# A change to a kernel

A Trainium2 kernel in raw Bass. Each change is traced through the code before it is run; then its result is given, and at the end why.

## The inputs

From the reference program:

~~~python
kernel_name = 'mk_flamingo_gated_d2_seqx_r4_84d505'
~~~

The reference program's inputs, by name, type and shape:

~~~text
x: float32 [2, 512, 1024]
ctx_4096: float32 [2, 1024, 1024]
g_xattn: float32 [2]
g_ffn: float32 [2]
L0_xattn_x1_scale: float32 [1]
L0_xattn_x1_zp: float32 [1]
L0_xattn_x2_scale: float32 [1]
L0_xattn_x2_zp: float32 [1]
L0_ffn_W_base: float32 [1024, 1024]
L0_ffn_b_base: float32 [1024]
L0_ffn_enc0: float32 [32, 1024]
L0_ffn_enc1: float32 [8, 1024]
L0_ffn_coefs0: float32 [3, 1024, 32]
L0_ffn_coefs1: float32 [3, 1024, 8]
L0_ffn_mask0: bool [3, 1024, 32]
L0_ffn_mask1: bool [3, 1024, 8]
L1_xattn_Wq: float32 [1536, 1024]
L1_xattn_Wk: float32 [384, 1024]
L1_xattn_Wv: float32 [384, 1024]
L1_xattn_Wo: float32 [1024, 1536]
L1_ffn_router_weight: float32 [64, 1024]
L1_ffn_router_bias: float32 [64]
L1_ffn_expert_bias: float32 [64, 1024]
~~~

## The kernel

This version passes the check below. Parts that the changes do not touch are left out, as marked.

~~~python
from contextlib import ExitStack
import concourse.bass as bass
from concourse import mybir
from concourse.alu_op_type import AluOpType as ALU
ACT = mybir.ActivationFunctionType
F32 = mybir.dt.float32
F16 = mybir.dt.float16
U8 = mybir.dt.uint8
I32 = mybir.dt.int32
AX = mybir.AxisListType.X
P = 128
D = 1024
NC = D // P
B, QL, CTX = 2, 512, 1024
NT = B * QL // P
TPB = QL // P
SL = CTX + QL
NS = SL // P
KV, G, HD = 4, 4, 96
KVD = KV * HD
QG = G * HD
NJ = QG // P
VW = 2 * HD
E, R = 3, 40
R2, RK = 64, 104
NE, TOP = 64, 8
# ... lines 27 to 34 left out
NSB = SL // 512
TS = B * KV
UPS = TPB * G
NU = TS * UPS
PT = 4
HSLAB = 2 * NC * P
HI, LO = 0, 1
def flamingo(nc, x_d, ctx_d, ctx_t_d, par_d, ident_d, wk_d, wv_d, wq_d, wo_d, wb_d, bb_d, ft_d,
             coef_d, mask_d, enc_d, rw_d, rb_d, eb_d, out_d):
    with ExitStack() as ctx:
# ... lines 45 to 79 left out
        o_tok = view(region_c, 8192 + PT * SL, 2 * QG, F32).rearrange("p (r n) -> p r n", r=2)
# ... lines 81 to 86 left out
        o_t = view(region_q, 13824, 2 * 2 * QG).rearrange("p (r h j q) -> p r h j q", r=2, h=2, j=NJ)
# ... lines 88 to 106 left out
        ident = sb("ident", [P, P], F32)
# ... lines 108 to 114 left out
        mv = sb("mv", [P, 2], F32)
        var_c = sb("var_c", [P, 4 * NT], F32)
        nmean = sb("nmean", [P, 4 * NT], F32)
        rstd = sb("rstd", [P, 4 * NT], F32)
        nmr = sb("nmr", [P, 4 * NT], F32)
        mhalf = sb("mhalf", [P, 1], F32)
# ... lines 121 to 158 left out
        bn_step, bn_go, ln_var, ln_pow, ln_ok = sem("bn_step"), sem("bn_go"), sem("ln_var"), sem("ln_pow"), sem("ln_ok")
# ... lines 160 to 179 left out
        sc_ready, max_ok, e32_ok, exp_ok, plo_ok, pv_ok = (
            sem(n) for n in ("sc_ready", "max_ok", "e32_ok", "exp_ok", "plo_ok", "pv_ok"))
        pt_hi_ld = [sem(f"pt_hi_ld{r}") for r in range(PT)]
        pt_lo_ld = [sem(f"pt_lo_ld{r}") for r in range(PT)]
        inv_ok, part_ok, o_ok = sem("inv_ok"), sem("part_ok"), sem("o_ok")
        o_hi_ok, o_lo_ok, wo_ready, wo_free = (sem(n) for n in ("o_hi_ok", "o_lo_ok", "wo_ready", "wo_free"))
# ... lines 186 to 188 left out
        lt_ready, lt_hi, lt_lo = sem("lt_ready"), sem("lt_hi"), sem("lt_lo")
# ... lines 190 to 196 left out
        def cols(t, start, n):
            return t[:, bass.ds(start, n)]
# ... lines 199 to 205 left out
        def bank(i, n=512, m=P):
            return ps[0:m, i, 0:n]
# ... lines 208 to 211 left out
        def split_passes(a, b):
            return ((a(HI), b(HI)), (a(HI), b(LO)), (a(LO), b(HI)))
# ... lines 214 to 217 left out
        LN1, LN2, LN3, LN4 = 0, NT, 2 * NT, 3 * NT
# ... lines 219 to 228 left out
        LAST = NU - UPS
        STATS4 = {-2: 0, 0: 1, 3: 2, 7: 3, 11: 4, 15: 5}
# ... lines 231 to 254 left out
        def o_at(m):
            return (m - 7) // 4 if m >= 7 and m % 4 == 3 else None
# ... lines 257 to 260 left out
        def _(sp):
# ... lines 262 to 311 left out
            sp.dma_start(ident[:, :], ident_d).then_inc(id_ld, 16)
# ... lines 313 to 413 left out
            def turn_o(k):
                if k >= 2:
                    sp.wait_ge(wo_ready, 2 * k - 2)
                for h, ready in ((HI, o_hi_ok), (LO, o_lo_ok)):
                    sp.wait_ge(ready, k + 1)
                    sp.dma_start_transpose(o_t[:, k % 2, h, :, :], o_cast[:, h, :]).then_inc(o_ld[k % 2], 16)
            def turn4(i):
                for h, ready in ((HI, y4_hi), (LO, y4_lo)):
# ... lines 422 to 427 left out
            for m in range(NU):
                t, u = m // UPS, m % UPS
                if o_at(m) is not None and m < NU - 1:
                    turn_o(o_at(m))
                if m - LAST in LOW4:
                    turn4(LOW4[m - LAST])
                if m >= PT:
                    sp.wait_ge(pv_ok, m - PT + 1)
                sp.wait_ge(exp_ok, m + 1)
# ... lines 437 to 451 left out
                if q_end(m) is not None:
                    if t > 0 and q_end(m) == 0:
                        sp.wait_ge(sc_ready, UPS * t)
                    load_q(t + 1, q_end(m))
                if t % 2 == 0 and u in WQ_LOAD and t < TS - 2:
                    load_wq(t // 2 + 1, WQ_LOAD[u])
                if t % 2 == 1 and u in WO_LOAD and t < TS - 1:
# ... lines 459 to 465 stand in the diff
            for i in range(3, NT):
                store(i)
            sp.wait_ge(out_st, 16 * NT)
        @block.tensor
        def _(pe):
            def passes(out, pairs, first, last):
                for n, (a, b) in enumerate(pairs):
                    ins = nc.tensor.matmul(out, a, b, start=first and n == 0, stop=last and n == len(pairs) - 1)
                return ins
            def by_tile(out):
                return out.rearrange("p (t k) -> p t k", t=TPB)
            def project_k(t, chunk_wait, x_of, shape=lambda out: out):
                if t > 0:
                    pe.wait_ge(k_lo_ok, NJ * t)
                for c in range(NC):
                    chunk_wait(c)
                    for j in range(NJ):
                        ins = passes(shape(bank(j)), split_passes(lambda h: wk[:, h, c, j * P:(j + 1) * P],
                                                                  lambda h: x_of(c, h)), c == 0, c == NC - 1)
                        if c == NC - 1:
                            ins.then_inc(k_ready, 1)
            def key_terms(chunks, hw, hx, first=False, last=False):
                for c in chunks:
                    for j in range(NJ):
                        ins = nc.tensor.matmul(bank(j), wk[:, hw, c, j * P:(j + 1) * P], ctx_t[:, 0, c, hx, :],
                                               start=first, stop=last and c == chunks[-1])
                        if last and c == chunks[-1]:
                            ins.then_inc(k_ready, 1)
            def first_keys():
# ... lines 495 to 498 left out
                key_terms((0,), LO, HI)
                pe.wait_ge(c0_lo, 1)
                key_terms((0,), HI, LO)
                for s in range(RING):
# ... lines 503 to 507 left out
                    key_terms(chunks, LO, HI)
                    pe.wait_ge(c_split, s + 1)
                    key_terms(chunks, HI, LO, last=s == RING - 1)
            def project_v(t, tt, tile_of, chunk_wait=lambda c: None):
                if t > 0 or tt > 1:
                    pe.wait_ge(v_lo_ok, 4 * t + max(0, tt - 1))
                for c in range(NC):
                    chunk_wait(c)
                    ins = passes(bank(3 + tt % 2, KVD), split_passes(lambda h: tile_of(c, h), lambda h: wv[:, h, c, :]),
                                 c == 0, c == NC - 1)
                ins.then_inc(v_ready, 1)
# ... lines 519 to 533 left out
            def fourier(chunks):
                for c in chunks:
                    pe.wait_ge(ld[c % RING], 16 * (CY_F + c // RING + 1))
                    table = stage[:, c % RING, :].bitcast(F16).rearrange("p (h n) -> p h n", h=2)
                    for half in range(2):
# ... lines 539 to 541 left out
                        ins = nc.tensor.matmul(bank(half, 512, R), w_hl[:, c, 0:R], table[:, LO, hs],
                                               start=False, stop=c == NC - 1, skip_group_check=True)
                    ins.then_inc(f_used, 1)
# ... lines 545 to 578 left out
            def cross(i):
# ... lines 580 to 587 left out
                for half in range(2):
                    for c in range(NC):
                        ins = nc.tensor.matmul(bank(2 * ((i + 1) % 2) + half), cols(ln_t, i * HSLAB + c * P, P),
                                               cols(q2, (i // TPB * NC + c) * D + half * 512, 512),
                                               start=c == 0, stop=c == NC - 1)
                    ins.then_inc(xa_ready, 1)
            def ffn_half(i, half):
# ... lines 595 to 598 left out
                for c in range(NC):
                    ins = passes(bank(4 + half),
# ... lines 601 to 603 left out
                ins.then_inc(ff_ready, 1)
# ... lines 605 to 630 left out
            def value_product(at, tt):
                pe.wait_ge(v_lo_ok, 5 * 4 + tt - 1 if tt < 2 else 5 * 4 + tt)
                for c in range(NC):
                    ins = passes(bank(at, KVD), split_passes(lambda h: latent(TPB + tt)(c, h), lambda h: wv[:, h, c, :]),
                                 c == 0, c == NC - 1)
                ins.then_inc(v_ready, 1)
# ... lines 637 to 643 left out
            def q_product(at, b, j, part):
                for c, n, a, x in q_parts(b, j):
                    if part is not None and c // (NC // 2) != part:
                        continue
                    ins = nc.tensor.matmul(by_tile(bank(at)), a, x,
                                           start=c == 0 and n == 0, stop=c == NC - 1 and n == 2)
                    if c == NC - 1 and n == 2:
                        ins.then_inc(q_ready, 1)
            def out_product(at, w):
                k, half = w // 2, w % 2
                pe.wait_ge(o_ld[k % 2], 2 * use(k, 2))
                for j in range(NJ):
                    ins = passes(bank(at), split_passes(lambda h: o_t[:, k % 2, h, j, :],
                                                        lambda h: wo[:, h, j, half * 512:(half + 1) * 512]),
                                 j == 0, j == NJ - 1)
                ins.then_inc(wo_ready, 1)
            def scores(m):
# ... lines 661 to 665 left out
                if m >= 2:
                    pe.wait_ge(exp_ok, m - 1)
                for n, (hq, hk) in enumerate(((HI, HI), (HI, LO), (LO, HI))):
                    for sb_ in range(NSB):
                        ins = nc.tensor.matmul(bank(NSB * (m % 2) + sb_), q_head[0:HD, b, h, hq, qt * P:(qt + 1) * P],
                                               k_head[0:HD, b, hk, sb_ * 512:(sb_ + 1) * 512], start=n == 0, stop=n == 2)
                ins.then_inc(sc_ready, 1)
            def weigh(m):
# ... lines 674 to 677 left out
                if m > 0:
                    pe.wait_ge(o_ok, m)
                pe.wait_ge(pt_hi_ld[m % PT], use(m, PT))
                pe.wait_ge(pt_lo_ld[m % PT], use(m, PT))
                for i in range(NS):
                    nc.tensor.matmul(bank(6, VW), pt_hi[:, m % PT, i, :], v_head[:, b, i, :],
                                     start=i == 0, stop=False, skip_group_check=True)
                    ins = nc.tensor.matmul(bank(6, HD), pt_lo[:, m % PT, i, :], v_head[:, b, i, 0:HD],
                                           start=False, stop=i == NS - 1, skip_group_check=True)
                ins.then_inc(pv_ok, 1)
# ... lines 688 to 696 left out
            def router_last(at, i):
                for c in range(NC):
                    ins = passes(bank(at, NE), split_passes(lambda h: slab(i, h)[:, c * P:(c + 1) * P],
                                                            lambda h: rw[:, c, h * NE:(h + 1) * NE]), c == 0, c == NC - 1)
                ins.then_inc(lg_ready, 1)
            def expert_turn(at, i):
                pe.wait_ge(wt_ok, i + 1)
                nc.tensor.transpose(wide(at, F16)[:, 0:P], w_tok[:, i % 2, :], ident_h[:, :]).then_inc(wx_ready, 1)
            def expert_mix(at, i, half):
                pe.wait_ge(wx_ok, i + 1)
                hs = slice(half * 512, (half + 1) * 512)
                nc.tensor.matmul(bank(at), w_exp[:, i % 2, :], eb_hi[:, hs], start=True, stop=False)
                nc.tensor.matmul(bank(at), w_exp[0:NE, i % 2, :], eb_lo[:, hs], start=False, stop=True
                                 ).then_inc(mix_ready, 1)
            def side_free(m):
# ... lines 712 to 714 left out
                pe.wait_ge(q_free, NJ + sum(q_end(v) is not None for v in before))
                if any(wo_at(v) is not None for v in before):
                    pe.wait_ge(wo_free, sum(wo_at(v) is not None for v in before))
                if any(v - LAST in MIX for v in before):
                    pe.wait_ge(fin_ok, sum(v - LAST in MIX for v in before))
            pe.wait_ge(k_lo_ok, 6 * NJ)
            for m in range(NU):
# ... lines 722 to 725 left out
                last = m - LAST
                if last in ROUTE:
                    pe.wait_ge(o_ok, m - LAG)
                    router(6, ROUTE[last])
                if last in TURN_W:
                    pe.wait_ge(o_ok, m - LAG)
# ... lines 732 to 736 left out
                elif q_at(m) is not None:
# ... lines 738 to 742 left out
                elif w is not None:
                    pe.wait_ge(w_split, wo_n(w // 16) + RING)
                    side_free(m)
                    out_product(7, w)
                elif last in MIX:
                    side_free(m)
                    expert_mix(7, *MIX[last])
                if m >= LAG:
                    if last in ROUTE:
                        pe.wait_ge(lg_step, ROUTE[last] + 1)
# ... lines 753 to 790 stand in the diff
            router(5, 5)
            pe.wait_ge(fin_ok, 8)
            expert_mix(7, 4, 0)
# ... lines 794 to 800 stand in the diff
                                              y4_buf[:, 1, c * P:(c + 1) * P], ident[:, :])
                ins.then_inc(t7_ready, 1)
            pe.wait_ge(lg_step, 6)
            router(5, 6)
            pe.wait_ge(wo_free, 63)
# ... lines 806 to 813 left out
            pe.wait_ge(wo_free, 64)
# ... lines 815 to 822 left out
        def _(act):
            def copy(out, in_):
                return nc.scalar.activation(out, in_, ACT.Copy)
            def affine(out, in_, scale, bias):
                return nc.scalar.activation(out, in_, ACT.Identity, scale=scale, bias=bias)
            def keys(t):
                if t > 0:
                    act.wait_ge(kv_stored, 48 * t)
                for j in range(NJ):
                    act.wait_ge(k_ready, NJ * t + j + 1)
                    copy(k_out[:, j, HI, :], bank(j)).then_inc(k_hi_ok, 1)
            def values(t, tt):
                act.wait_ge(v_ready, 4 * t + tt + 1)
                copy(v_out[:, :, tt, 0:HD], bank(3 + tt % 2, KVD).rearrange("p (k d) -> p k d", k=KV)
                     ).then_inc(v_hi_ok, 1)
            def normalise(out, i, ln):
                act.wait_ge(ln_ok, ln + i + 1)
                return affine(out, x_tile(i), cols(rstd, ln + i, 1), cols(nmr, ln + i, 1))
            def split_kv_weights(w, s):
                act.wait_ge(w_ld[w][s], 16)
                cs = slice(2 * s, 2 * s + 2)
                copy((wk, wv)[w][:, HI, cs, :], w_land[:, w, cs, :]).then_inc(w_hi, 1)
            def split_ctx(t, pieces=range(RING)):
                if t >= 2:
                    act.wait_ge(v_ready, 4 * (t - 1))
                for s in pieces:
                    act.wait_ge(ld[s], 16 * (CY_B + 4 * (t // 2) + t % 2 + 1))
                    copy(ctx_t[:, t % 2, 2 * s:2 * s + 2, HI, :],
# ... lines 851 to 862 left out
            def add_beta(i):
                act.wait_ge(beta_ok, i + 1)
                nc.scalar.activation(x_tile(i), x_tile(i), ACT.Identity, bias=cols(beta, i, 1)).then_inc(xb_ok, 1)
# ... lines 866 to 871 left out
            copy(ctx_t[:, 0, 0, HI, :], stage[:, 0, 0:QL]).then_inc(c0_hi, 1)
            act.wait_ge(w0_ld, 16)
            copy(wk[:, HI, 0, :], w_land[:, 0, 0, :]).then_inc(w0_hi, 1)
            act.wait_ge(ld[0], 16)
            copy(ctx_t[:, 0, 1, HI, :], stage[:, 0, QL:2 * QL]).then_inc(c_hi, 1)
            act.wait_ge(w_ld[0][0], 16)
            copy(wk[:, HI, 1, :], w_land[:, 0, 1, :]).then_inc(w_hi, 1)
# ... lines 879 to 888 left out
            copy(ident_h[:, :], ident[:, :]).then_inc(const_ok, 1)
# ... lines 890 to 922 left out
            copy(w_hl[:, :, 0:R], w_sum[:, :, :]).then_inc(wsum_hi, 1)
# ... lines 924 to 938 left out
            copy(enc[0:RK, 1, :], enc_f[0:RK, :]).then_inc(enc_hi, 1)
            copy(enc[0:R2, 0, :], enc_f[0:R2, :]).then_inc(enc_hi, 1)
# ... lines 941 to 952 left out
            copy(u_t[0:R, 0, :], ps[0:R, 0:2, :].rearrange("p b n -> p (b n)")).then_inc(u_hi, 1)
            copy(u_t[R2:RK, 0, :], ps[0:R, 0:2, :].rearrange("p b n -> p (b n)")).then_inc(u_hi, 1)
            for c in range(NC):
                act.wait_ge(we_sum, 2 * (c + 1))
                copy(w_eff[:, HI, c, :], stage[:, c % RING, :]).then_inc(we_hi, 1)
            act.wait_ge(bb_ld, 16)
            nc.scalar.activation(bias_rows, bias_rows, ACT.Copy, scale=tg[:, 2:3]).then_inc(bias_ok, 1)
            def take_high(n, y):
                if n >= 4:
                    act.wait_ge(turned[n % 4], landed(n - 4))
                copy(cast[:, n % 4, HI, :], y).then_inc(cast_hi, 1)
# ... lines 964 to 989 left out
            for j in range(NJ):
                act.wait_ge(k_ready, NJ * 5 + j + 1)
                copy(k_out[:, j, HI, :], bank(j)).then_inc(k_hi_ok, 1)
            values(4, TPB - 1)
            def wq_hi(cycle, s):
                act.wait_ge(ld[s], 16 * (cycle + 1))
                copy(wq[:, HI, 2 * s:2 * s + 2, :], stage[:, s, 0:2 * QG].rearrange("p (c n) -> p c n", c=2)
                     ).then_inc(w_hi, 1)
            def wo_hi(cycle, s):
                act.wait_ge(ld[s], 16 * (cycle + 1))
                copy(wo[:, HI, :, s * 256:(s + 1) * 256], stage[:, s, 0:NJ * 256].rearrange("p (j n) -> p j n", j=NJ)
                     ).then_inc(w_hi, 1)
            def take_q(n, at):
# ... lines 1003 to 1006 left out
                nc.scalar.activation(q_blk[:, j, HI, :], bank(at), ACT.Copy, scale=SCALE).then_inc(q_hi, 1)
            def take_o(k):
                act.wait_ge(o_ok, G * (k + 1))
                if k > 0:
                    act.wait_ge(o_ld[(k - 1) % 2], 2 * use(k - 1, 2))
                copy(o_cast[:, HI, :], o_tok[:, k % 2, :]).then_inc(o_hi_ok, 1)
# ... lines 1013 to 1021 left out
            copy(rw[:, :, 0:NE], stage[:, 0, 0:NC * NE].rearrange("p (c n) -> p c n", c=NC)).then_inc(w_hi, 1)
            for s in range(1, RING):
                c0, c1 = EB_CUTS[s - 1:s + 1]
                act.wait_ge(ld[s], 16 * (CY_E + 1))
                copy(eb_hi[:, c0:c1], stage[:, s, 0:c1 - c0]).then_inc(w_hi, 1)
            def expert_norm(i):
# ... lines 1028 to 1030 left out
                normalise(y4_buf[:, i % 2, :], i, LN4).then_inc(y4_ok, 1)
                act.wait_ge(y4_ok, i + 1)
                copy(y4_cast[:, i % 2, HI, :], y4_buf[:, i % 2, :]).then_inc(y4_hi, 1)
# ... lines 1034 to 1037 left out
            def expert_weights(at, i):
                act.wait_ge(wx_ready, i + 1)
                if i >= 2:
                    act.wait_ge(mix_ready, 2 * (i - 1))
                copy(w_exp[:, i % 2, :], wide(at, F16)[:, 0:P]).then_inc(wx_ok, 1)
            def expert_scale(i):
                act.wait_ge(wt_ok, i + 1)
                affine(x_tile(i), x_tile(i), x_scale[:, i:i + 1], x_bias[:, i:i + 1]).then_inc(xs_ok, 1)
# ... lines 1046 to 1052 stand in the diff
                rows = ps[:, NSB * (m % 2):NSB * (m % 2 + 1), :].rearrange("p b n -> p (b n)")
                act.wait_ge(max_ok, m + 1)
                if m >= 2:
                    act.wait_ge(plo_ok, m - 1)
                nc.scalar.activation(p32[:, m % 2, :], rows, ACT.Exp, bias=p_max[:, m % 4:m % 4 + 1],
                                     accum_out=den[:, m % 4:m % 4 + 1]).then_inc(e32_ok, 1)
                if m in V_AT:
                    act.wait_ge(v_ready, 5 * 4 + V_AT[m] + 1)
                    copy(v_last[:, :, V_AT[m] - 2, 0:HD], bank(7, KVD).rearrange("p (k d) -> p k d", k=KV)
                         ).then_inc(v_hi_ok, 1)
                if q_end(m) is not None:
# ... lines 1064 to 1066 left out
                nc.scalar.activation(p_hi[:, m % 2, :], rows, ACT.Exp, bias=p_max[:, m % 4:m % 4 + 1]
                                     ).then_inc(exp_ok, 1)
                if t % 2 == 0 and u in WO_SPLIT:
                    if t > 0:
                        act.wait_ge(wo_ready, 8 * t)
                    wo_hi(CY_G + t, WO_SPLIT[u])
                if t % 2 == 0 and u in WQ_SPLIT and t < TS - 2:
                    act.wait_ge(q_ready, NJ * (t + 2))
                    wq_hi(CY_G + 1 + t, WQ_SPLIT[u])
                if last in NORM4:
                    expert_norm(NORM4[last])
                if last in ROUTE:
# ... lines 1079 to 1093 stand in the diff
            expert_exp(5)
            act.wait_ge(ln_ok, LN4 + 8)
            act.wait_ge(y4_lo, 6)
            for half in range(2):
                hs = slice(half * 512, (half + 1) * 512)
                affine(y4_buf[:, 1, hs], x_tile(7, half * 512, 512), cols(rstd, LN4 + 7, 1), cols(nmr, LN4 + 7, 1)
                       ).then_inc(y7_ok, 1)
            for half in range(2):
                act.wait_ge(t7_ready, half + 1)
                copy(slab(7, HI)[:, half * 512:(half + 1) * 512], bank(half)).then_inc(t7_hi, 1)
# ... lines 1104 to 1107 left out
            expert_weights(4, 6)
            expert_weights(3, 7)
            act.wait_ge(wt_ok, 8)
            affine(x_tile(7), x_tile(7), x_scale[:, 7:8], x_bias[:, 7:8]).then_inc(xs_ok, 1)
        @block.vector
# ... lines 1113 to 1119 stand in the diff
                    ins = nc.vector.bn_stats(bn[:, half, :], x_tile(i, half * 512, 512))
                ins.then_inc(bn_step, 1)
                dve.wait_ge(bn_step, 2 * n + 1)
# ... lines 1123 to 1128 stand in the diff
                for j in range(NJ):
                    dve.wait_ge(k_hi_ok, NJ * t + j + 1)
                    minus(k_out[:, j, LO, :], bank(j), k_out[:, j, HI, :]).then_inc(k_lo_ok, 1)
            def values(t, tt):
                dve.wait_ge(v_hi_ok, 4 * t + tt + 1)
                minus(v_out[:, :, tt, HD:VW], bank(3 + tt % 2, KVD).rearrange("p (k d) -> p k d", k=KV),
# ... lines 1135 to 1141 left out
            def split_kv_weights(w, s):
                cs, k = slice(2 * s, 2 * s + 2), (wk, wv)[w]
                dve.wait_ge(w_hi, RING * w + s + 1)
                minus(k[:, LO, cs, :], w_land[:, w, cs, :], k[:, HI, cs, :]).then_inc(w_split, 1)
            def quant_ctx(b, n):
# ... lines 1147 to 1151 left out
                nc.vector.tensor_scalar(cols(q2, (NC * b + n) * D, D), stage[:, s, :], MAGIC, MAGIC + MID,
                                        ALU.add, ALU.subtract).then_inc(n_done, 1)
            def quant_x(i):
# ... lines 1155 to 1162 left out
                nc.vector.reduce_sum(cols(row_q, i, 1), q, axis=AX).then_inc(rowq_ok, 1)
                dve.wait_ge(rowq_ok, i + 1)
                nc.vector.tensor_scalar(cols(beta, i, 1), cols(row_q, i, 1), col(CR), col(CK), ALU.mult, ALU.add
                                        ).then_inc(beta_ok, 1)
            dve.wait_ge(w0_hi, 1)
            minus(wk[:, LO, 0, :], w_land[:, 0, 0, :], wk[:, HI, 0, :]).then_inc(w0_lo, 1)
            dve.wait_ge(w_hi, 1)
            minus(wk[:, LO, 1, :], w_land[:, 0, 1, :], wk[:, HI, 1, :]).then_inc(w_split, 1)
# ... lines 1171 to 1178 left out
            scalar(0, ALPHA, tg[:, 0:1], par[:, S1:S1 + 1], par[:, S2:S2 + 1], ALU.mult, ALU.mult)
            scalar(1, D1, par[:, Z1:Z1 + 1], -1.0, MID, ALU.mult, ALU.add)
            scalar(2, D2, par[:, Z2:Z2 + 1], -1.0, MID, ALU.mult, ALU.add)
# ... lines 1182 to 1184 left out
            nc.vector.tensor_scalar(col(TGW), tg[:, 2:3], 1.0 / WS, None, ALU.mult).then_inc(scal_ok, 1)
            dve.wait_ge(scal_ok, 1)
            keys(0)
            dve.wait_ge(x_ld, 16 * TPB)
# ... lines 1189 to 1206 left out
            dve.wait_ge(x_ld, 2 * 16 * TPB)
# ... lines 1208 to 1214 left out
            nc.vector.tensor_tensor(coef, coef, mask, ALU.mult).then_inc(wsum_step, 1)
# ... lines 1216 to 1221 left out
            minus(w_hl[:, :, R2:RK], w_sum[:, :, :], w_hl[:, :, 0:R]).then_inc(wsum_ok, 1)
# ... lines 1223 to 1236 left out
            minus(enc[R2:RK, 0, :], enc_f[R2:RK, :], enc[R2:RK, 1, :]).then_inc(enc_ok, 1)
# ... lines 1238 to 1245 left out
            minus(u_t[0:R, 1, :], ps[0:R, 0:2, :].rearrange("p b n -> p (b n)"), u_t[0:R, 0, :]).then_inc(u_lo, 1)
# ... lines 1247 to 1264 left out
            def take_low(n, y):
                dve.wait_ge(cast_hi, n + 1)
                minus(cast[:, n % 4, LO, :], y, cast[:, n % 4, HI, :]).then_inc(cast_lo, 1)
# ... lines 1268 to 1289 left out
            def add_ffn(i, half):
# ... lines 1291 to 1296 left out
                if half == 1:
                    dve.wait_ge(ff_ok, 2 * i + 2)
                    stats(i, LN3)
# ... lines 1300 to 1302 left out
            for i in range(1, NT):
                if i <= TPB:
# ... lines 1305 to 1310 left out
            for tt in range(TPB - 1):
                values(4, tt)
            keys(5)
            values(4, TPB - 1)
            def split_wq(n, s):
                dve.wait_ge(w_hi, n + 1)
                minus(wq[:, LO, 2 * s:2 * s + 2, :], stage[:, s, 0:2 * QG].rearrange("p (c n) -> p c n", c=2),
                      wq[:, HI, 2 * s:2 * s + 2, :]).then_inc(w_split, 1)
            def take_low_q(n, at):
                j = n % NJ
                dve.wait_ge(q_hi, n + 1)
                nc.vector.scalar_tensor_tensor(q_blk[:, j, LO, :], bank(at), SCALE, q_blk[:, j, HI, :],
                                               ALU.mult, ALU.subtract).then_inc(q_free, 1)
            def add_out(at, w):
                i = TPB * (w // 8 % B) + w % 8 // 2
                xh = x_tile(i, (w % 2) * 512, 512)
                dve.wait_ge(wo_ready, w + 1)
                nc.vector.scalar_tensor_tensor(xh, bank(at), tg[:, 1:2], xh, ALU.mult, ALU.add
                                               ).then_inc(wo_free, 1)
# ... lines 1330 to 1336 left out
            def take_out(m):
# ... lines 1338 to 1343 left out
                dve.wait_ge(pv_ok, m + 1)
                nc.vector.tensor_scalar(o_part[:, :], bank(6, VW)[:, HD:VW], d, None, ALU.mult).then_inc(part_ok, 1)
                dve.wait_ge(part_ok, m + 1)
                nc.vector.scalar_tensor_tensor(o_tok[:, k % 2, h * HD:(h + 1) * HD], bank(6, HD), d, o_part[:, :],
# ... lines 1348 to 1354 stand in the diff
                dve.wait_ge(lg_step, i + 1)
                nc.vector.reduce_max(nmx[:, i:i + 1], logit[:, i, :], axis=AX, negate=True).then_inc(lg_ok, 1)
            def choose_first(i):
                k, one = i % 2, slice(i, i + 1)
# ... lines 1359 to 1365 left out
                nc.vector.tensor_scalar(mscale[:, one], einv[:, one], tg[:, 3:4], None, ALU.mult).then_inc(top_ok, 1)
            def choose(r, i, tiles=1):
                n, both = 4 + TOP_STEPS * (r - 4), slice(i, i + tiles)
                ks = slice(i % 2, i % 2 + tiles)
# ... lines 1370 to 1378 left out
                nc.vector.tensor_scalar(mscale[:, both], einv[:, both], tg[:, 3:4], None, ALU.mult).then_inc(top_step, 1)
                dve.wait_ge(top_step, n + 2)
                nc.vector.tensor_tensor(ascale[:, both], wsum8[:, both], mscale[:, both], ALU.mult)
                minus(p, p, rest[:, ks, :]).then_inc(top_step, 1)
# ... lines 1383 to 1385 left out
                dve.wait_ge(ln_ok, LN4 + i + tiles)
                nc.vector.tensor_copy(w_tok[:, ks, 0:NE], p)
                nc.vector.tensor_tensor(x_bias[:, both], ascale[:, both], cols(nmr, LN4 + i, tiles), ALU.mult)
                nc.vector.tensor_tensor(x_part[:, both], ascale[:, both], cols(rstd, LN4 + i, tiles), ALU.mult
# ... lines 1390 to 1392 left out
                minus(w_tok[:, ks, NE:2 * NE], p, w_tok[:, ks, 0:NE]).then_inc(wt_ok, tiles)
            def add_mix(at, i, half, scaled=None):
                xh = x_tile(i, half * 512, 512)
                dve.wait_ge(xs_ok, i + 1 if scaled is None else scaled)
                dve.wait_ge(mix_ready, 2 * i + half + 1)
                nc.vector.scalar_tensor_tensor(xh, bank(at), mscale[:, i:i + 1], xh, ALU.mult, ALU.add
# ... lines 1399 to 1406 left out
            minus(rw[:, :, NE:2 * NE], stage[:, 0, 0:NC * NE].rearrange("p (c n) -> p c n", c=NC), rw[:, :, 0:NE]
                  ).then_inc(w_split, 1)
            for s in range(1, RING):
                c0, c1 = EB_CUTS[s - 1:s + 1]
                dve.wait_ge(w_hi, W_E + s + 1)
                minus(eb_lo[:, c0:c1], stage[0:NE, s, 0:c1 - c0], eb_hi[0:NE, c0:c1]).then_inc(w_split, 1)
            dve.wait_ge(rb_ld, 16)
            for m in range(NU):
                t, u = m // UPS, m % UPS
                last = m - LAST
# ... lines 1417 to 1423 left out
                if m in V_AT:
                    dve.wait_ge(v_hi_ok, 5 * 4 + V_AT[m] + 1)
                    minus(v_last[:, :, V_AT[m] - 2, HD:VW], bank(7, KVD).rearrange("p (k d) -> p k d", k=KV),
                          v_last[:, :, V_AT[m] - 2, 0:HD]).then_inc(v_lo_ok, 1)
                if q_end(m) is not None:
                    take_low_q(NJ * (t + 1) + q_end(m), 7)
                if wo_at(m) is not None:
                    add_out(7, wo_at(m))
                if last in MIX:
                    add_mix(7, *MIX[last])
                if m >= LAG:
# ... lines 1435 to 1462 stand in the diff
            add_mix(6, 4, 1)
            for half in range(2):
                hs = slice(half * 512, (half + 1) * 512)
                dve.wait_ge(t7_hi, half + 1)
                minus(slab(7, LO)[:, hs], bank(half), slab(7, HI)[:, hs]).then_inc(t7_lo, 1)
# ... lines 1468 to 1473 left out
            nc.vector.tensor_scalar(x_tile(6), x_tile(6), x_scale[:, 6:7], x_bias[:, 6:7], ALU.mult, ALU.add
# ... lines 1475 to 1481 left out
        def _(pool):
            def tt(out, a, b, op):
                return nc.gpsimd.tensor_tensor(out, a, b, op)
            def deviations(i, ln):
                n = ln + i
                pool.wait_ge(ln_var, n + 1)
                tt(cols(rstd, n, 1), cols(var_c, n, 1), mhalf[:, :], ALU.pow).then_inc(ln_pow, 1)
                pool.wait_ge(ln_pow, n + 1)
                tt(cols(nmr, n, 1), cols(nmean, n, 1), cols(rstd, n, 1), ALU.mult).then_inc(ln_ok, 1)
            def split_ctx(t, pieces):
                for s in pieces:
                    pool.wait_ge(c_hi, RING * t + s + 1)
                    tt(ctx_t[:, t % 2, 2 * s:2 * s + 2, LO, :], stage[:, s, :].rearrange("p (c n) -> p c n", c=2),
                       ctx_t[:, t % 2, 2 * s:2 * s + 2, HI, :], ALU.subtract).then_inc(c_split, 1)
            def sum_chunks(b, chunks):
                for n in chunks:
                    rows = cols(q2, (NC * b + n) * D, D)
                    pool.wait_ge(n_done, NC * b + n + 1)
                    if n == 1:
                        if b > 0:
                            pool.wait_ge(cs_ready, 2 * b)
                        ins = tt(csum, cols(q2, NC * b * D, D), rows, ALU.add)
                    else:
                        pool.wait_ge(csum_step, (NC - 2) * b + n - 1)
                        ins = tt(csum, csum, rows, ALU.add)
                    ins.then_inc(csum_ok if n == NC - 1 else csum_step, 1)
            def add_columns(b):
                pool.wait_ge(cs_ok, 2 * b + 2)
                for k in range(TPB):
                    i = TPB * b + k
                    pool.wait_ge(xb_ok, i + 1)
                    tt(x_tile(i), x_tile(i), bc_buf[:, b, :], ALU.add).then_inc(xc_ok, 1)
            nc.gpsimd.memset(mhalf[:, :], -0.5).then_inc(half_ok, 1)
# ... lines 1515 to 1518 left out
            tt(ctx_t[:, 0, 0, LO, :], stage[:, 0, 0:QL], ctx_t[:, 0, 0, HI, :], ALU.subtract).then_inc(c0_lo, 1)
            pool.wait_ge(c_hi, 1)
            tt(ctx_t[:, 0, 1, LO, :], stage[:, 0, QL:2 * QL], ctx_t[:, 0, 1, HI, :], ALU.subtract).then_inc(c_split, 1)
# ... lines 1522 to 1542 left out
            for c in range(NC):
                pool.wait_ge(we_hi, c + 1)
                tt(w_eff[:, LO, c, :], stage[:, c % RING, :], w_eff[:, HI, c, :], ALU.subtract).then_inc(we_ok, 1)
                if c >= 5:
                    deviations(c - 5, LN2)
# ... lines 1548 to 1550 left out
            deviations(3, LN2)
            pool.wait_ge(bias_ok, 1)
            for i in range(3):
                add_bias(i)
                deviations(4 + i, LN2)
            deviations(7, LN2)
            for i in range(NT):
                if i >= 3:
                    add_bias(i)
                deviations(i, LN3)
            def take_low_o(k):
                pool.wait_ge(o_hi_ok, k + 1)
                tt(o_cast[:, LO, :], o_tok[:, k % 2, :], o_cast[:, HI, :], ALU.subtract).then_inc(o_lo_ok, 1)
            def expert_low(i):
                pool.wait_ge(y4_hi, i + 1)
                tt(y4_cast[:, i % 2, LO, :], y4_buf[:, i % 2, :], y4_cast[:, i % 2, HI, :], ALU.subtract
                   ).then_inc(y4_lo, 1)
            def split_wq(n, s):
                pool.wait_ge(w_hi, n + 1)
                tt(wq[:, LO, 2 * s:2 * s + 2, :], stage[:, s, 0:2 * QG].rearrange("p (c n) -> p c n", c=2),
                   wq[:, HI, 2 * s:2 * s + 2, :], ALU.subtract).then_inc(w_split, 1)
            def split_wo(n, s):
                pool.wait_ge(w_hi, n + 1)
                cs = slice(s * 256, (s + 1) * 256)
                tt(wo[:, LO, :, cs], stage[:, s, 0:NJ * 256].rearrange("p (j n) -> p j n", j=NJ), wo[:, HI, :, cs],
                   ALU.subtract).then_inc(w_split, 1)
            def choose_rest(i):
                k, one = i % 2, slice(i, i + 1)
                p = logit[:, i, :]
                pool.wait_ge(top_ok, i + 1)
                tt(ascale[:, one], wsum8[:, one], mscale[:, one], ALU.mult)
# ... lines 1582 to 1585 left out
                pool.wait_ge(ln_ok, LN4 + i + 1)
                nc.gpsimd.tensor_copy(w_tok[:, k, 0:NE], p)
                tt(x_bias[:, one], ascale[:, one], cols(nmr, LN4 + i, 1), ALU.mult)
                tt(x_part[:, one], ascale[:, one], cols(rstd, LN4 + i, 1), ALU.mult).then_inc(rest_step, 1)
                pool.wait_ge(rest_step, 2 * i + 2)
                tt(x_scale[:, one], x_part[:, one], ones_f[:, :], ALU.add)
                tt(w_tok[:, k, NE:2 * NE], p, w_tok[:, k, 0:NE], ALU.subtract).then_inc(wt_ok, 1)
            nc.gpsimd.memset(ones_f[:, :], 1.0).then_inc(half_ok, 1)
            pool.wait_ge(half_ok, 2)
            for m in range(NU):
# ... lines 1596 to 1602 stand in the diff
                pool.wait_ge(exp_ok, m + 1)
                if m >= 2:
                    pool.wait_ge(pt_lo_ld[(m - 2) % PT], use(m - 2, PT))
                tt(p_lo[:, m % 2, :], p32[:, m % 2, :], p_hi[:, m % 2, :], ALU.subtract).then_inc(plo_ok, 1)
                if t % 2 == 0 and u in WO_SPLIT:
# ... lines 1608 to 1619 stand in the diff
           L1_ffn_router_bias, L1_ffn_expert_bias):
    import concourse.bacc as bacc
    import numpy as np
    from concourse.bass_utils import run_bass_kernel_spmd
    c = np.ascontiguousarray
# ... lines 1625 to 1638 left out
    halves[:, LO] = table - halves[:, HI]
# ... lines 1640 to 1644 left out
    host = {
# ... lines 1646 to 1650 left out
        "ident": np.eye(P, dtype=np.float32),
# ... lines 1652 to 1672 left out
~~~

## The check

Each version is built for the chip and then run in the instruction-level simulator with its race detector on. The run must end, and the outputs must be finite and agree with the reference within bounds. A version can fail by a data race, a semaphore race, a deadlock, NaN or inf, wrong values, a read of memory that it has not written, or a refusal by the build. The simulator fills memory that was never written with NaN and refuses most reads of bytes that still belong to an earlier tile.

## Change 1, to the kernel above

~~~diff
--- before.py
+++ after.py
@@ -459,7 +459,6 @@
                     load_wo(t // 2 + 1, WO_LOAD[u])
                 if m - LAST in STORE:
                     store(STORE[m - LAST])
-            turn_o(o_at(NU - 1))
             turn4(5)
             store(2)
             turn4(6)
@@ -753,38 +752,43 @@
                     if last in TURN_W:
                         pe.wait_ge(wx_ok, TURN_W[last] + 1)
                     weigh(m - LAG)
-            def turn_last(js):
+            def turn_last(at, k, js):
                 for j in js:
-                    ins = nc.tensor.transpose(bank(4)[:, j * P:(j + 1) * P], o_tok[:, 1, j * P:(j + 1) * P], ident[:, :])
+                    ins = nc.tensor.transpose(bank(at)[:, j * P:(j + 1) * P], o_tok[:, k % 2, j * P:(j + 1) * P],
+                                              ident[:, :])
                 ins.then_inc(lt_ready, 1)
-            def out_last(at, half, js):
+            def out_last(at, k, half, js):
                 for j in js:
-                    ins = passes(bank(at), split_passes(lambda h: o_t[:, 1, h, j, :],
+                    ins = passes(bank(at), split_passes(lambda h: o_t[:, k % 2, h, j, :],
                                                         lambda h: wo[:, h, j, half * 512:(half + 1) * 512]),
                                  j == 0, j == NJ - 1)
                 if j == NJ - 1:
                     ins.then_inc(wo_ready, 1)
+            pe.wait_ge(exp_ok, NU - 1)
+            pe.wait_ge(o_ok, NU - 4)
+            turn_last(0, 30, (0, 1, 2))
             weigh(NU - 3)
             pe.wait_ge(fin_ok, 5)
             expert_mix(7, 2, 1)
+            pe.wait_ge(lt_lo, 1)
+            out_last(1, 30, 0, (0, 1, 2))
             weigh(NU - 2)
+            out_last(2, 30, 1, (0, 1, 2))
             pe.wait_ge(exp_ok, NU)
             expert_mix(5, 3, 0)
             pe.wait_ge(o_ok, NU - 1)
-            turn_last((0, 1))
+            turn_last(4, 31, (0, 1))
             weigh(NU - 1)
             pe.wait_ge(fin_ok, 6)
             expert_mix(7, 3, 1)
-            pe.wait_ge(lt_lo, 1)
-            out_last(2, 0, (0, 1))
-            out_last(3, 1, (0, 1))
+            pe.wait_ge(lt_lo, 2)
+            out_last(0, 31, 0, (0, 1))
+            out_last(3, 31, 1, (0, 1))
             pe.wait_ge(o_ok, NU)
-            turn_last((2,))
-            out_product(0, 60)
-            out_product(1, 61)
-            pe.wait_ge(lt_lo, 2)
-            out_last(2, 0, (2,))
-            out_last(3, 1, (2,))
+            turn_last(4, 31, (2,))
+            pe.wait_ge(lt_lo, 3)
+            out_last(0, 31, 0, (2,))
+            out_last(3, 31, 1, (2,))
             pe.wait_ge(fin_ok, 7)
             expert_turn(5, 4)
             pe.wait_ge(wx_ok, 5)
@@ -794,7 +798,7 @@
             expert_mix(6, 4, 1)
             expert_turn(4, 5)
             for half in range(2):
-                pe.wait_ge(wo_free, 61 + half)
+                pe.wait_ge(wo_free, 63 - half)
                 pe.wait_ge(y7_ok, half + 1)
                 for c in range(half * NC // 2, (half + 1) * NC // 2):
                     ins = nc.tensor.transpose(bank(half)[:, c % 4 * P:(c % 4 + 1) * P],
@@ -1046,7 +1050,7 @@
             for m in range(NU):
                 t, u = m // UPS, m % UPS
                 last = m - LAST
-                if o_at(m) is not None:
+                if o_at(m) is not None and m < NU - 1:
                     take_o(o_at(m))
                 if last in TURN_W:
                     expert_weights(6, TURN_W[last])
@@ -1079,15 +1083,15 @@
                     expert_exp(ROUTE[last])
                 if last in SCALE_X:
                     expert_scale(SCALE_X[last])
-            def take_last(js):
-                act.wait_ge(lt_ready, 1 + js.start // 2)
-                if js.start == 0:
-                    act.wait_ge(wo_ready, 60)
-                copy(o_t[:, 1, HI, js, :], bank(4)[:, js.start * P:js.stop * P].rearrange("p (j q) -> p j q", q=P)
+            def take_last(n, at, k, js):
+                act.wait_ge(lt_ready, n)
+                act.wait_ge(wo_ready, 2 * k - 2)
+                copy(o_t[:, k % 2, HI, js, :], bank(at)[:, js.start * P:js.stop * P].rearrange("p (j q) -> p j q", q=P)
                      ).then_inc(lt_hi, 1)
+            take_last(1, 0, 30, slice(0, 3))
             expert_norm(5)
-            take_last(slice(0, 2))
-            take_last(slice(2, 3))
+            take_last(2, 4, 31, slice(0, 2))
+            take_last(3, 4, 31, slice(2, 3))
             expert_norm(6)
             expert_weights(5, 4)
             expert_scale(4)
@@ -1113,7 +1117,7 @@
         def _(dve):
             def minus(out, a, b):
                 return nc.vector.tensor_tensor(out, a, b, ALU.subtract)
-            def stats(i, ln):
+            def stats(i, ln, here=False):
                 n = ln + i
                 dve.sem_inc(bn_go, 1)
                 for half in range(2):
@@ -1123,6 +1127,13 @@
                 dve.sem_inc(bn_go, 1)
                 nc.vector.bn_aggr(mv[:, :], bn[:, :, :]).then_inc(bn_step, 1)
                 dve.wait_ge(bn_step, 2 * n + 2)
+                if here:
+                    nc.vector.tensor_scalar(cols(nmean, n, 1), mv[:, 0:1], -1.0, None, ALU.mult)
+                    nc.vector.tensor_tensor(cols(rstd, n, 1), cols(var_c, n, 1), mhalf[:, :], ALU.pow).then_inc(ln_pow, 1)
+                    dve.wait_ge(ln_pow, n + 1)
+                    nc.vector.tensor_tensor(cols(nmr, n, 1), cols(nmean, n, 1), cols(rstd, n, 1), ALU.mult
+                                            ).then_inc(ln_ok, 1)
+                    return
                 nc.vector.tensor_scalar(cols(nmean, n, 1), mv[:, 0:1], -1.0, None, ALU.mult)
                 nc.vector.tensor_scalar(cols(var_c, n, 1), mv[:, 1:2], EPS, None, ALU.add).then_inc(ln_var, 1)
             def keys(t):
@@ -1348,7 +1359,7 @@
                                                ALU.mult, ALU.add).then_inc(o_ok, 1)
             def expert_stats(i):
                 dve.wait_ge(wo_free, 8 * (TS - 2) + 2 * i + 2)
-                stats(i, LN4)
+                stats(i, LN4, here=False)
             def logits(at, i):
                 dve.wait_ge(lg_ready, i + 1)
                 nc.vector.tensor_tensor(logit[:, i, :], bank(at, NE), rb[:, :], ALU.add).then_inc(lg_step, 1)
@@ -1435,28 +1446,29 @@
                     take_out(m - LAG)
                 if last in STATS4:
                     expert_stats(STATS4[last])
-            def take_low_last(js):
-                dve.wait_ge(lt_hi, 1 + js.start // 2)
-                minus(o_t[:, 1, LO, js, :], bank(4)[:, js.start * P:js.stop * P].rearrange("p (j q) -> p j q", q=P),
-                      o_t[:, 1, HI, js, :]).then_inc(lt_lo, 1)
+            def take_low_last(n, at, k, js):
+                dve.wait_ge(lt_hi, n)
+                minus(o_t[:, k % 2, LO, js, :], bank(at)[:, js.start * P:js.stop * P].rearrange("p (j q) -> p j q", q=P),
+                      o_t[:, k % 2, HI, js, :]).then_inc(lt_lo, 1)
+            take_low_last(1, 0, 30, slice(0, 3))
             invert(NU - 3)
             take_out(NU - 3)
             add_mix(7, 2, 1)
+            add_out(1, 60)
             invert(NU - 2)
             take_out(NU - 2)
+            add_out(2, 61)
             add_mix(5, 3, 0)
-            take_low_last(slice(0, 2))
+            take_low_last(2, 4, 31, slice(0, 2))
+            expert_stats(6)
             invert(NU - 1)
             take_out(NU - 1)
-            take_low_last(slice(2, 3))
+            take_low_last(3, 4, 31, slice(2, 3))
+            add_out(0, 62)
+            add_out(3, 63)
+            expert_stats(7)
             add_mix(7, 3, 1)
             choose(4, 4)
-            add_out(0, 60)
-            add_out(1, 61)
-            expert_stats(6)
-            add_out(2, 62)
-            add_out(3, 63)
-            expert_stats(7)
             logits(5, 5)
             choose(5, 5)
             add_mix(7, 4, 0)
@@ -1596,7 +1608,7 @@
                 t, u = m // UPS, m % UPS
                 if m - LAST in CHOOSE_REST:
                     choose_rest(CHOOSE_REST[m - LAST])
-                if o_at(m) is not None:
+                if o_at(m) is not None and m < NU - 1:
                     take_low_o(o_at(m))
                 if m - LAST in LOW4:
                     expert_low(LOW4[m - LAST])
@@ -1608,12 +1620,10 @@
                     split_wo(wo_n(t // 2) + WO_SPLIT[u], WO_SPLIT[u])
                 if t % 2 == 0 and u in WQ_SPLIT and t < TS - 2:
                     split_wq(wq_n(t // 2 + 1) + WQ_SPLIT[u], WQ_SPLIT[u])
-                if m - LAST in STATS4:
+                if STATS4.get(m - LAST, TPB + 1) <= TPB:
                     deviations(STATS4[m - LAST], LN4)
             expert_low(5)
-            deviations(6, LN4)
             expert_low(6)
-            deviations(7, LN4)
 def kernel(x, ctx_4096, g_xattn, g_ffn, L0_xattn_x1_scale, L0_xattn_x1_zp, L0_xattn_x2_scale, L0_xattn_x2_zp,
            L0_ffn_W_base, L0_ffn_b_base, L0_ffn_enc0, L0_ffn_enc1, L0_ffn_coefs0, L0_ffn_coefs1, L0_ffn_mask0,
            L0_ffn_mask1, L1_xattn_Wq, L1_xattn_Wk, L1_xattn_Wv, L1_xattn_Wo, L1_ffn_router_weight,
~~~

### Trace

1. Hunks in order.
- SP: the last `turn_o(o_at(NU - 1))` goes.
- PE: `turn_last`/`out_last` take a bank and k. Tile k=30 is now transposed into bank 0 and its products go to banks 1 and 2. k=31 uses bank 4, then banks 0 and 3. The `out_product(0, 60)` and `out_product(1, 61)` calls go.
- PE: the y4 transposes wait on `wo_free` 63 - half.
- ACT: `take_o` is skipped at m=127; `take_last(n, at, k, js)` runs three times.
- DVE: `stats` gains `here=False` with an in-place rstd/nmr branch; `expert_stats` passes `here=False`; the tail is reordered.
- Pool: `take_low_o` is skipped at m=127; `deviations` in the loop is filtered by `STATS4.get(m - LAST, TPB + 1) <= TPB`; `deviations(6, LN4)` and `deviations(7, LN4)` go.

2. Constants. NT = 8, TPB = 4, SL = 1536, NSB = 3, TS = 8, UPS = 16, NU = 128, LAST = 112. Even m scores into banks 0-2, odd m into banks 3-5. LN4 = 24.

3. Does the bank 0 transpose for k=30 meet the score readers of m=126? `pe.wait_ge(exp_ok, NU - 1)` waits for 127 exps, so m=126 has finished its second Exp. That Exp comes after the max and the first Exp of m=126. The scores of m=127 sit in banks 3-5. Banks 0-2 are free.

4. Is `o_tok[:, 0]` complete for k=30? It covers m=120..123, and `pe.wait_ge(o_ok, NU - 4)` is 124. Units 124..127 belong to k=31, slot 1, so nothing rewrites slot 0. This closes.

5. `o_t` slots. `take_last(1, 0, 30, ...)` writes slot 0 after `wo_ready` 58, meaning products 56 and 57 (k=28, same slot) are done. `take_last(2, 4, 31, ...)` waits for 60, so products 58 and 59 (k=29, slot 1) are done. The skipped m=127 steps belonged to `o_at(127)` = 30, and its SP transfer is the one removed. The skips match, and no waiter on that `o_ld` remains, because `out_product` 60/61 is gone too.

6. Bank reuse in the tail. `out_last(0, 31, ...)` overwrites bank 0 after `lt_lo` 2. That count follows the first `take_low_last`, the last reader of the k=30 transpose. Bank 4's second transpose, `(2,)`, also follows `lt_lo` 2, which orders both the ACT and the DVE reads of the first part. Bank 3 is written after `exp_ok` 128. For the y4 transposes, `wo_free` 63 covers `add_out(0, 62)` in bank 0, and 62 covers `add_out(1, 60)` in bank 1. All are ordered.

7. Who raises `ln_ok` for LN4 tiles now? In the printed code there are two places: Pool `deviations`, with `.then_inc(ln_ok, 1)`, and the new `if here:` branch of `stats`. The Pool filter by hand:
- m-LAST = -2 gives 0, 0 gives 1, 3 gives 2, 7 gives 3 and 11 gives 4; all are at most 4, so they run.
- m-LAST = 15 gives 5, and 5 <= 4 is false, so it is skipped.
- Any other m gives the default 5 and is skipped, with no KeyError.

So Pool runs LN4 tiles 0..4 only, and the calls for 6 and 7 are deleted.

8. Does DVE supply tiles 5, 6 and 7? `expert_stats` calls `stats(i, LN4, here=False)`, for every i. The branch is not taken, and DVE falls through to the old pair that ends in `.then_inc(ln_var, 1)`. Could a hidden call pass `here=True`? The parameter is introduced by this diff and the omitted lines are untouched by it, so none can. The new branch is dead code; its lack of a `var_c` write therefore never matters.

9. Final count. LN1, LN2 and LN3 give 24, and LN4 tiles 0..4 bring `ln_ok` to 29. The printed waiters above that are:
- ACT `expert_norm(5)`, through `normalise`: `act.wait_ge(ln_ok, ln + i + 1)` = 30.
- ACT `act.wait_ge(ln_ok, LN4 + 8)` = 32.
- DVE `choose`, with `dve.wait_ge(ln_ok, LN4 + i + tiles)`: `choose(5, 5)` needs 30.

Nothing raises the count past 29.

10. Following the stall. After the loop ACT runs `take_last(1, 0, 30, ...)`, whose inputs arrive, so `lt_hi` becomes 1. It then blocks in `expert_norm(5)` on 30. `take_last(2, ...)` is behind it on the same in-order stream, so `lt_hi` stays at 1. DVE finishes `take_low_last(1, ...)`, takes out units 125 and 126, and blocks in `take_low_last(2, ...)` on `lt_hi` 2. PE blocks at `pe.wait_ge(lt_lo, 2)`. Pool `expert_low(5)` waits on `y4_hi` 6, which ACT would raise after the normalise. SP `turn4(5)` waits on the same signal. All five streams stop, on every schedule.

11. Is anything met earlier? Up to that stop the new work is the k=30 transpose, its copy and subtract, and products 60 and 61. Steps 3-6 order these. `add_out(1, 60)` and `add_out(2, 61)` wait for `wo_ready` 61 and 62, raised in that order by PE. Operands are legal: ACT and DVE read PSUM, and the transposes write fp32 to PSUM from fp32 data. No build limit is touched, since nothing is allocated.

12. Weighing. The certain fault is the missing producer of `ln_ok` for LN4 tiles 5..7: Pool dropped them while `here=False` keeps DVE from taking them over. No race was found ahead of it. The forecast is a hang, with ACT waiting for `ln_ok` 30 while the value stays at 29.

Verdict before the run: it deadlocks (chance of passing: 2 in 100).

### Result

The version deadlocked.

~~~text
DeadlockException: Deadlock detected!
simulate(): machine quiescent with 45 timeline(s) still parked — deadlock:
  core 0 I-10900: parked on SemWait { wait: SyncWait { sync_type: semaphore, id: 145, ant_name: Some("ln_ok"), wait_mode: sem_ge_imm, wait_value: Some(30), wait_reg: None }, receive_overhead_ns: 8 }
  core 0 I-1275: parked on SemWait { wait: SyncWait { sync_type: semaphore, id: 224, ant_name: Some("y4_hi"), wait_mode: sem_ge_imm, wait_value: Some(6), wait_reg: None }, receive_overhead_ns: 0 }
  core 0 I-13130: parked on SemWait { wait: SyncWait { sync_type: semaphore, id: 229, ant_name: Some("lt_hi"), wait_mode: sem_ge_imm, wait_value: Some(2), wait_reg: None }, receive_overhead_ns: 7 }
  core 0 I-14075: parked on SemWait { wait: SyncWait { sync_type: semaphore, id: 224, ant_name: Some("y4_hi"), wait_mode: sem_ge_imm, wait_value: Some(6), wait_reg: None }, receive_overhead_ns: 35 }
  core 0 I-9433: parked on SemWait { wait: SyncWait { sync_type: semaphore, id: 230, ant_name: Some("lt_lo"), wait_mode: sem_ge_imm, wait_value: Some(2), wait_reg: None }, receive_overhead_ns: 29 }
[cut]
~~~

## Trying a fix

Steps 7 to 10 found it: `here=False` leaves LN4 tiles 5 to 7 without a producer, so ACT parks on `ln_ok` 30, and `lt_hi` 2, `lt_lo` 2 and both `y4_hi` 6 waits follow. The message is cut. Enabling `here` also requires the EPS variance, because that branch never writes `var_c`.

~~~diff
--- before.py
+++ after.py
@@ -1130,5 +1130,5 @@
                 if here:
                     nc.vector.tensor_scalar(cols(nmean, n, 1), mv[:, 0:1], -1.0, None, ALU.mult)
-                    nc.vector.tensor_tensor(cols(rstd, n, 1), cols(var_c, n, 1), mhalf[:, :], ALU.pow).then_inc(ln_pow, 1)
+                    nc.vector.tensor_scalar(cols(rstd, n, 1), mv[:, 1:2], EPS, -0.5, ALU.add, ALU.pow).then_inc(ln_pow, 1)
                     dve.wait_ge(ln_pow, n + 1)
                     nc.vector.tensor_tensor(cols(nmr, n, 1), cols(nmean, n, 1), cols(rstd, n, 1), ALU.mult
@@ -1360,5 +1360,5 @@
             def expert_stats(i):
                 dve.wait_ge(wo_free, 8 * (TS - 2) + 2 * i + 2)
-                stats(i, LN4, here=False)
+                stats(i, LN4, here=i > TPB)
             def logits(at, i):
                 dve.wait_ge(lg_ready, i + 1)
~~~

`i > TPB` is the exact complement of the Pool filter, so DVE raises `ln_pow` and `ln_ok` from 29 to 32. The rstd now comes from `mv` with EPS, so no unwritten `var_c` column is read. The remaining risks are the handover of both semaphores from Pool to DVE, which the unit 124 value product likely orders, the add-then-pow form on DVE, and a fault further down the reordered tail. A pass is more likely than not. Chance of passing: 82 in 100.

The patched version was refused by the build.

~~~text
DOES NOT COMPILE: (TensorScalarPtr: I-13102)Source Kernel "kernel:"File "kernel.py",line 1132 [INTERNAL_ERROR] [NCC_IXCG864] ISA check failed
 6# 0x0000555FE8DDA59B in bin/walrus_driver
[cut]
~~~

### A second try, on top of the first

The first try named the right producer, but its patch fell short: the build refused it, so nothing was simulated. The message, whose backtrace is cut, names a `TensorScalarPtr`, I-13102, at line 1132 with "ISA check failed". Counting from the change's hunk header, `if here:` is 1130, the `nmean` write 1131 and the patched add-then-pow 1132. The refused instruction is therefore the Vector power. The original form in that branch, a Vector `tensor_tensor` with `ALU.pow` over an unwritten `var_c`, is likely no better: every other printed power runs on Pool. A repair has to raise `ln_ok` to 32 without a Vector power. Pool's `deviations`, already built and checked for all tiles, does so; only the transfer of that arithmetic is undone, while the early k=30 work and new order stay.

~~~diff
--- before.py
+++ after.py
@@ -1118,5 +1118,5 @@
             def minus(out, a, b):
                 return nc.vector.tensor_tensor(out, a, b, ALU.subtract)
-            def stats(i, ln, here=False):
+            def stats(i, ln):
                 n = ln + i
                 dve.sem_inc(bn_go, 1)
@@ -1128,11 +1128,4 @@
                 nc.vector.bn_aggr(mv[:, :], bn[:, :, :]).then_inc(bn_step, 1)
                 dve.wait_ge(bn_step, 2 * n + 2)
-                if here:
-                    nc.vector.tensor_scalar(cols(nmean, n, 1), mv[:, 0:1], -1.0, None, ALU.mult)
-                    nc.vector.tensor_scalar(cols(rstd, n, 1), mv[:, 1:2], EPS, -0.5, ALU.add, ALU.pow).then_inc(ln_pow, 1)
-                    dve.wait_ge(ln_pow, n + 1)
-                    nc.vector.tensor_tensor(cols(nmr, n, 1), cols(nmean, n, 1), cols(rstd, n, 1), ALU.mult
-                                            ).then_inc(ln_ok, 1)
-                    return
                 nc.vector.tensor_scalar(cols(nmean, n, 1), mv[:, 0:1], -1.0, None, ALU.mult)
                 nc.vector.tensor_scalar(cols(var_c, n, 1), mv[:, 1:2], EPS, None, ALU.add).then_inc(ln_var, 1)
@@ -1360,5 +1353,5 @@
             def expert_stats(i):
                 dve.wait_ge(wo_free, 8 * (TS - 2) + 2 * i + 2)
-                stats(i, LN4, here=i > TPB)
+                stats(i, LN4)
             def logits(at, i):
                 dve.wait_ge(lg_ready, i + 1)
@@ -1621,8 +1614,10 @@
                 if t % 2 == 0 and u in WQ_SPLIT and t < TS - 2:
                     split_wq(wq_n(t // 2 + 1) + WQ_SPLIT[u], WQ_SPLIT[u])
-                if STATS4.get(m - LAST, TPB + 1) <= TPB:
+                if m - LAST in STATS4:
                     deviations(STATS4[m - LAST], LN4)
             expert_low(5)
+            deviations(6, LN4)
             expert_low(6)
+            deviations(7, LN4)
 def kernel(x, ctx_4096, g_xattn, g_ffn, L0_xattn_x1_scale, L0_xattn_x1_zp, L0_xattn_x2_scale, L0_xattn_x2_zp,
            L0_ffn_W_base, L0_ffn_b_base, L0_ffn_enc0, L0_ffn_enc1, L0_ffn_coefs0, L0_ffn_coefs1, L0_ffn_mask0,
~~~

Pool again turns each of the eight LN4 `ln_var` increments into one `ln_ok`, ending at 32. ACT can normalise tile 5 and release `take_last(2, 4, 31, ...)`; DVE then reaches `expert_stats(6)` and later `expert_stats(7)`, neither of which needs a later Pool result, so no cycle forms. The Vector power is gone. What remains is a race in the part of the reordered tail that the first run never reached; the bank and slot orders were traced, so a pass is likely. Chance of passing: 88 in 100.

The patched version passed the check.

The pass confirms that Pool's restored `deviations` supply the missing counts, with the early k=30 work and the reordered tail in place. It cures the fault; the patched version was not run on a chip. It gives up DVE's own `rstd`/`nmr` arithmetic. The second try's "has to raise `ln_ok` to 32 without a Vector power" was not shown in full by the message: the build refused one form, and the `tensor_tensor` power was never built. Also, the first forecast's handover order was a guess at left-out lines. No other printed place needs mending.

## Why change 1 failed

The deciding rule comes from the code: a wait for at least a count is met only by increments that are executed, and code behind a false flag executes none. Before the change, Pool's `if m - LAST in STATS4:` and its two tail calls protected these lines, one `deviations` per LN4 tile.

The first try met a separate limit. The build's instruction check refused a DVE `tensor_scalar` with `ALU.add, ALU.pow`. The message names no operand, so it shows that this form is refused and nothing about the `tensor_tensor` form.

A chip would hang too, since the Trainium skill's page on debugging hangs counts an unsatisfiable semaphore wait among the causes of a hang; not run there.

The trace in hindsight. The steps that decided it are 7 to 9, and their counts hold. Step 9's list of printed waiters above 29 is incomplete: it leaves out ACT's `expert_norm(6)`, which needs `ln_ok` 31. Step 8 set the missing `var_c` write aside as dead code, which held for that version but became a condition once the first try enabled the branch. Step 11's remark that operands are legal did not weigh `ALU.pow` on DVE, which that version never emitted and which mattered only once the branch was enabled. The patched version keeps the bank and slot changes of steps 3 to 6, so its pass supports their ordering in the simulator.

To carry over. When a change moves a semaphore's producer from one engine to another behind a flag, read the flag's value at each call and count the increments still executed against the highest wait. Before enabling the flag, check that the branch writes all it reads and that the new engine accepts each operation.
